# A change to a kernel

A Trainium2 kernel in raw Bass. Each change is traced through the code before it is run; then its result is given, and at the end why.

## The inputs

From the reference program:

~~~python
kernel_name = 'mk_gnn_ffn_d1_gnn_r32_de2da1'
~~~

The reference program's inputs, by name, type and shape:

~~~text
x: float32 [3125, 256]
src: int32 [53125]
dst: int32 [53125]
L0_gnn_W_proj1: float32 [256, 256]
L0_gnn_b_proj1: float32 [256]
L0_gnn_W_l1: float32 [256, 256]
L0_gnn_b_l1: float32 [256]
L0_gnn_W_r1: float32 [256, 256]
L0_gnn_W_proj2: float32 [256, 256]
L0_gnn_b_proj2: float32 [256]
L0_gnn_W_l2: float32 [256, 256]
L0_gnn_b_l2: float32 [256]
L0_gnn_W_r2: float32 [256, 256]
L0_ffn_W_fx: float32 [256, 512]
L0_ffn_b_fx: float32 [512]
L0_ffn_W_x: float32 [256, 512]
L0_ffn_b_x: float32 [512]
L0_ffn_W_slice: float32 [64, 64]
L0_ffn_b_slice: float32 [64]
L0_ffn_W_q: float32 [64, 64]
L0_ffn_W_k: float32 [64, 64]
L0_ffn_W_v: float32 [64, 64]
L0_ffn_W_out: float32 [512, 256]
L0_ffn_b_out: float32 [256]
L0_ffn_temperature: float32 [1, 8, 1, 1]
~~~

## The kernel

This version passes the check below. Parts that the changes do not touch are left out, as marked.

~~~python
from contextlib import ExitStack
import concourse.bass as bass
from concourse import mybir
ALU = mybir.AluOpType
ACT = mybir.ActivationFunctionType
AX_X = mybir.AxisListType.X
F32 = mybir.dt.float32
F16 = mybir.dt.float16
I32 = mybir.dt.int32
U32 = mybir.dt.uint32
P = 128
C = 256
KC = C // P
class Chain:
# ... lines 15 to 20 left out
    def loop(self, passes, per):
        self.done = passes * per
        self.start, self.per = self.n, per
    def end(self, passes):
        assert self.n == self.start + self.per, (self.n - self.start, self.per)
        self.n, self.done = self.start + passes * self.per, 0
def kernel_body(nc, x, src, dst, Wp1, bp1, Wl1, bl1, Wr1, Wp2, bp2, Wl2, bl2, Wr2,
# ... lines 28 to 32 left out
    T = N // TN
# ... lines 34 to 36 left out
    COARSE = 512
# ... lines 38 to 60 left out
    EARLY = T - 6
    EARLY_GROUPS = {n: [g for g in range(LEAD) if g * (T + 2 - EARLY) // LEAD == n - EARLY] for n in range(EARLY, T + 2)}
# ... lines 63 to 81 left out
    with ExitStack() as ctx:
# ... lines 83 to 129 left out
        base5 = r.take([TN, 5])
# ... lines 131 to 143 left out
        coarse_f = r.take([TN, COARSE])
        below5 = r.take([TN, 5])
# ... lines 146 to 158 left out
        junk5 = r.take([TN, 5, COARSE], F16)
# ... lines 160 to 274 left out
        x_loaded = [sem(f"x_loaded{i}") for i in range(2)]
        mv_ready, std_ready, xn_ready, h_ready = (sem(n) for n in ("mv_ready", "std_ready", "xn_ready", "h_ready"))
        x_turned, hT_ready, xpT_done, xpT_ready, xr_done, xr_ready, y_done, hi_ready, lo_ready = (
            [sem(f"{n}{k}") for k in range(2)] for n in (
                "x_turned", "hT_ready", "xpT_done", "xpT_ready", "xr_done", "xr_ready", "y_done", "hi_ready", "lo_ready"))
        xr_stored = [[sem(f"xr_stored{k}_{j}") for j in range(2)] for k in range(2)]
        y_half_stored = [sem(f"y_half_stored{j}") for j in range(2)]
        dve_steps, act_steps, pool_steps = sem("dve_steps"), sem("act_steps"), sem("pool_steps")
        agg_done, o_ready, sq_done, nrm_ready = ([sem(f"{n}{k}") for k in range(2)] for n in (
            "agg_done", "o_ready", "sq_done", "nrm_ready"))
        xr_loaded = [[sem(f"xr_loaded{k}_{j}") for j in range(CT)] for k in range(2)]
        res_loaded = [sem(f"res_loaded{j}") for j in range(CT)]
        w2_in = sem("w2_in")
        y_in2 = [sem(f"y_in{j}") for j in range(3)]
        x1_ready, stats2_ready = sem("x1_ready"), sem("stats2_ready")
        x1_stored = [sem(f"x1_stored{j}") for j in range(CT)]
        var2_ready, std2_ready, slice_w_in, mid_w_in, f_ones = (sem(n) for n in (
            "var2_ready", "std2_ready", "slice_w_in", "mid_w_in", "f_ones"))
        f_loaded = [sem(f"f_loaded{j}") for j in range(R)]
        f_xn_ready, f_xt_done, f_xT_ready, lg_done, sub_ready, exp_ready, rs_ready, fw_ready, s_done, wT_done, wT_ready = (
            sem(n) for n in ("f_xn_ready", "f_xt_done", "f_xT_ready", "lg_done", "sub_ready", "exp_ready", "rs_ready",
                             "fw_ready", "s_done", "wT_done", "wT_ready"))
        mid_pe, mid_dve, mid_act = sem("mid_pe"), sem("mid_dve"), sem("mid_act")
        out_in = [sem(f"out_in{j}") for j in range(2)]
        out_stored = [sem(f"out_stored{j}") for j in range(2)]
        w_st_ready, out_done, out_ready = sem("w_st_ready"), sem("out_done"), sem("out_ready")
        block = ctx.enter_context(nc.Block())
        LAST = T - 1
        @block.sync
        def _(sp):
            def load_x(t, par):
                sp.dma_start(x_in[:, par, :], x_t[bass.ds(t, 1)].rearrange("a p c -> p (a c)")).then_inc(x_loaded[par], 16)
            def store_xr(n, par):
                sp.wait_ge(xr_ready[0], n + 1)
                sp.dma_start(xr_dram[bass.ds(n, 1)].rearrange("a p c -> p (a c)"), xr_o[:, par, :]).then_inc(xr_stored[0][par], 16)
            def load_layer(Wp, Wr, Wl, bp, bl, done):
                for w, d in ((wp, Wp), (wr, Wr), (wl, Wl)):
                    sp.dma_start(w[:, :, :], d.rearrange("(k p) c -> p k c", p=P)).then_inc(done, 16)
                sp.dma_start(bias_p[:, :], bp.rearrange("(k p) -> p k", p=P), allow_slow_non_contiguous=True).then_inc(done, 16)
                sp.dma_start(bias_l[:, :], bl.rearrange("(a c) -> a c", a=1).to_broadcast([P, C])).then_inc(done, 16)
            sp.dma_start(rows, dst.rearrange("(p k) -> p k", k=ROW)).then_inc(rows_in, 16)
            load_x(0, 0)
            load_x(1, 1)
            load_layer(Wp1, Wr1, Wl1, bp1, bl1, weights_in)
            sp.dma_start(temp, temperature.rearrange("a h b c -> a (h b c)")).then_inc(fold_in, 16)
            sp.dma_start(wxT, W_xT).then_inc(fold_in, 16)
            sp.dma_start(wsl, W_slice).then_inc(fold_in, 16)
            sp.dma_start(bxT, b_xT).then_inc(fold_in, 16)
            sp.dma_start(bsl, b_slice.rearrange("(a g) -> a g", a=1)).then_inc(fold_in, 16)
            sp.wait_ge(xn_ready, 1)
            load_x(2, 0)
            sp.wait_ge(xn_ready, 2)
            load_x(3, 1)
            sp.wait_ge(xn_ready, 3)
            load_x(4, 0)
            store_xr(0, 0)
            def load_and_store(i, par):
                t, m = 2 * i + 6 - par, 2 * i + 2 - par
                sp.wait_ge(xn_ready, 2 * i + 5 - par)
                load_x(t, par)
                store_xr(m, par)
            with sp.Fori(0, 2) as i:
                load_and_store(i, 1)
                load_and_store(i, 0)
            sp.wait_ge(fold_ready, 2)
            sp.dma_start(wxs_dram, wxs_o).then_inc(fold_stored, 16)
            sp.dma_start(bxs_dram, bxs_o.rearrange("a h g -> a (h g)")).then_inc(fold_stored, 16)
            with sp.Fori(2, 5) as i:
                load_and_store(i, 1)
                load_and_store(i, 0)
            sp.wait_ge(cnt_rows_ready, 1)
            sp.dma_start(cnt_dram.rearrange("(p c) -> p c", c=T), cnt).then_inc(cnt_out, 16)
            with sp.Fori(5, (T - 5) // 2) as i:
                load_and_store(i, 1)
                load_and_store(i, 0)
            for m in range(T - 4, T):
                store_xr(m, m % 2)
            sp.wait_ge(cnt_out, 16)
            sp.dma_start(rcnt[0:TN, :], cnt_dram.rearrange("(t p) -> p t", p=TN), allow_slow_non_contiguous=True).then_inc(cnt_in, 16)
            def load_xr(k, n, j, first, chunk=0):
                if not first:
                    if k == 0:
                        sp.wait_ge(x_turned[1], n - CT + 1)
                    else:
                        sp.wait_ge(x1_stored[j], 16 * chunk)
                sp.dma_start(o_t[:, j, :], (xr_dram, xr2_dram)[k][bass.ds(n, 1)].rearrange("a p c -> p (a c)")).then_inc(xr_loaded[k][j], 16)
            sp.wait_ge(x_turned[0], T)
            sp.wait_ge(xn_ready, T)
            sp.wait_ge(xr_stored[0][0], 16 * (T // 2 + 1))
            sp.wait_ge(xr_stored[0][1], 16 * (T // 2))
            for j in range(CT):
                load_xr(0, j, j, True)
            sp.wait_ge(y_done[0], T)
            sp.wait_ge(xr_done[0], T)
            sp.wait_ge(xr_ready[0], T)
            sp.wait_ge(xpT_ready[0], T)
            load_layer(Wp2, Wr2, Wl2, bp2, bl2, w2_in)
            with sp.Fori(1, CH) as ch:
                for j in range(CT):
                    load_xr(0, CT * ch + j, j, False)
            load_xr(0, LAST, 0, False)
            sp.wait_ge(agg_done[0], T)
            y_all = xp_dram.rearrange("(t p) c -> p t c", p=TN)
            for piece in range(3):
                for j in range(2):
                    sp.wait_ge(y_half_stored[j], 16 * 4 * (piece + 1))
                sp.dma_start(y[0:TN, 8 * piece:8 * piece + 8, :], y_all[:, 8 * piece:8 * piece + 8, :]).then_inc(y_in2[piece], 16)
            def load_res(n, j, first):
                if not first:
                    sp.wait_ge(x1_ready, n - CT + 1)
                sp.dma_start(x_res[:, j, :], x_t[bass.ds(n, 1)].rearrange("a p c -> p (a c)")).then_inc(res_loaded[j], 16)
            for j in range(CT):
                load_res(j, j, True)
            sp.wait_ge(xr_stored[1][1], 16 * (T // 2))
            for j in range(1, CT):
                load_xr(1, j, j, True)
            sp.wait_ge(xr_stored[1][0], 16 * (T // 2 + 1))
            sp.wait_ge(x_turned[1], T)
            load_xr(1, 0, 0, True)
            with sp.Fori(1, CH) as ch:
                for j in range(CT):
                    load_xr(1, CT * ch + j, j, False, ch)
                    load_res(CT * ch + j, j, False)
            load_xr(1, LAST, 0, False, CH)
            load_res(LAST, 0, False)
            sp.wait_ge(agg_done[1], T)
            sp.wait_ge(fold_stored, 32)
            sp.dma_start(wxs, wxs_dram).then_inc(slice_w_in, 16)
            sp.dma_start(bxs, bxs_dram).then_inc(slice_w_in, 16)
            def load_f(t, j, first):
                if not first:
                    sp.wait_ge(f_xn_ready, t - R + 1)
                sp.dma_start(f_in[:, j, :], x1_dram[bass.ds(t, 1)].rearrange("a p c -> p (a c)")).then_inc(f_loaded[j], 16)
            for j in range(CT):
                sp.wait_ge(x1_stored[j], 16 * CH)
                load_f(j, j, True)
            sp.dma_start(wfx, W_fx.rearrange("(k p) c -> p k c", p=P)).then_inc(mid_w_in, 16)
            sp.dma_start(bfx, b_fx.rearrange("(a c) -> a c", a=1)).then_inc(mid_w_in, 16)
            for w, d in ((wq, W_q), (wk, W_k), (wv, W_v)):
                sp.dma_start(w, d).then_inc(mid_w_in, 16)
            sp.dma_start(wo, W_out.rearrange("(h d) c -> d h c", d=D)).then_inc(mid_w_in, 16)
            sp.dma_start(bo, b_out.rearrange("(a c) -> a c", a=1)).then_inc(mid_w_in, 16)
            with sp.Fori(1, CH) as ch:
# ... lines 418 to 428 left out
            with sp.Fori(0, (T - 3) // 2) as i:
# ... lines 430 to 432 left out
        def _(pool):
# ... lines 434 to 437 left out
            pool.iota(base5, [[D5, 5]], base=0, channel_multiplier=T, **small)
# ... lines 439 to 469 left out
            with pool.Else():
# ... lines 471 to 480 left out
                with pool.Fori(1, E // N) as s_:
# ... lines 482 to 485 left out
            def general_gathers(k):
                table = g_y_dram if k == 0 else xp_dram
                def sweep(s_):
# ... lines 489 to 498 left out
                    with pool.Fori(0, ROUNDS) as i:
# ... lines 500 to 505 left out
                with pool.Else():
# ... lines 507 to 510 left out
                    with pool.Fori(0, T // GT) as s_:
# ... lines 512 to 533 left out
            with pool.Fori(1, CH) as ch:
# ... lines 535 to 550 left out
            with pool.Fori(1, CH) as ch:
# ... lines 552 to 569 left out
            with pool.Fori(1, CH) as ch:
# ... lines 571 to 576 left out
            with pool.Fori(0, T // 2) as i:
                store_out(2 * i, 0)
                store_out(2 * i + 1, 1)
            store_out(LAST, 0)
            pool.wait_ge(out_stored[0], 16 * (T // 2 + 1))
            pool.wait_ge(out_stored[1], 16 * (T // 2))
        @block.tensor
        def _(pe):
            def turn(k, n, src):
                pe.wait_ge((xn_ready, h_ready)[k], n + 1)
                if not isinstance(n, int) or n >= 1:
                    pe.wait_ge(hT_ready[k], n)
                for kc in range(KC):
                    last = pe.transpose(ps[:, 4, kc * TN:(kc + 1) * TN], src[:, kc * P:(kc + 1) * P], ident[0:TN, 0:TN])
                last.then_inc(x_turned[k], 1)
            def project(k, n, par):
                pe.wait_ge(hT_ready[k], n + 1)
                if not isinstance(n, int) or n >= 1:
                    pe.wait_ge(xpT_ready[k], n)
                for mc in range(KC):
                    for kc in range(KC):
                        last = pe.matmul(ps[:, 5, mc * TN:(mc + 1) * TN], wp[:, kc, mc * P:(mc + 1) * P], hT[:, par, kc, :],
                                         start=(kc == 0), stop=(kc == 1))
                last.then_inc(xpT_done[k], 1)
                if not isinstance(n, int) or n >= 1:
                    pe.wait_ge(xr_ready[k], n)
                for kc in range(KC):
                    last = pe.matmul(ps[0:TN, 7, 0:C], hT[:, par, kc, :], wr[:, kc, :], start=(kc == 0), stop=(kc == 1))
                last.then_inc(xr_done[k], 1)
            def times_wl(k, n, par):
                pe.wait_ge(xpT_ready[k], n + 1)
                if not isinstance(n, int) or n >= 1:
                    pe.wait_ge(lo_ready[k], n)
                for kc in range(KC):
                    last = pe.matmul(ps[0:TN, 6, 0:C], xpT[:, par, kc, :], wl[:, kc, :], start=(kc == 0), stop=(kc == 1))
                last.then_inc(y_done[k], 1)
            def front(n, par):
                if not isinstance(n, int) or n < T:
                    turn(0, n, xn[:, par, :])
                if not isinstance(n, int) or n >= 2:
                    times_wl(0, n - 2, par)
                if not isinstance(n, int) or 1 <= n <= T:
                    project(0, n - 1, 1 - par)
            def count(g, q):
                q %= GC
                bank, slot = BANK[q], OH_SLOT[q]
                pe.wait_ge(oh_ready, g + 1)
                if not isinstance(g, int) or g >= BANK_AGE[q]:
                    pe.wait_ge(stored, g - BANK_AGE[q] + 1)
                for a in range(SUB):
                    last = pe.matmul(ps[:, bank, a * KEYS:(a + 1) * KEYS], oh_low[:, slot * 2 + a // 2, :, a % 2],
                                     oh_key[:, slot * 2 + a // 2, :, a % 2], start=True, stop=True)
                last.then_inc(built, 1)
            pe.wait_ge(consts, 3)
            pe.wait_ge(step_ready, 1)
            pe.matmul(ps[0:TN, 3, 0:1], step, ones[0:TN, 0:1], start=True, stop=True).then_inc(r0_done, 1)
            front(0, 0)
            pe.wait_ge(weights_in, 16 * 5)
            for n in range(1, 5):
                front(n, n % 2)
            pe.wait_ge(fold_in, 16 * 5)
            for kc in range(KC):
                for h in range(H):
                    last = pe.matmul(ps[:, kc, h * G:(h + 1) * G], wxT[:, h, kc * P:(kc + 1) * P], wsl, start=True, stop=True)
            for h in range(H):
                last = pe.matmul(ps[0:1, 2, h * G:(h + 1) * G], bxT[:, h:h + 1], wsl, start=True, stop=True)
            last.then_inc(fold_done, 1)
# ... lines 644 to 651 stand in the diff
                if i >= 3:
# ... lines 653 to 663 stand in the diff
            pe.wait_ge(covered_ready, 1)
            pe.wait_ge(tables_ready, 10)
            for n in range(EARLY, T + 2):
                front(n, n % 2)
                for g in EARLY_GROUPS[n]:
                    count(g, g)
            pe.wait_ge(lo_ready[0], T)
            pe.wait_ge(xr_ready[0], T)
            is_covered = pe.value_load(covered[0:1, 0:1], min_val=0, max_val=1)
            def sum_tile(k, ch, j, general, steps):
                n = CT * ch + j
                if not isinstance(n, int) or n >= 2:
                    pe.wait_ge(sq_done[k], n - 1)
                if k == 0 and not general:
                    pe.wait_ge(stored, GC * ch + -(-T * (j + 1) // SUB) if not isinstance(n, int) or n < LAST else GROUPS)
                if general:
                    pe.wait_ge(g_sum_in[j], 16 * (ch + 1 + k * (CH + (j == 0))))
                    pe.matmul(ps[0:TN, j % 2, :], ident[0:TN, 0:TN], g_ring[0:TN, j, :], start=True, stop=True).then_inc(agg_done[k], 1)
                for t in range(T):
                    if not general:
                        if k == 1 and isinstance(n, int) and n == 0:
                            if t == LAST:
                                pe.wait_ge(lo_ready[1], T)
                            elif t % 8 == 0:
                                pe.wait_ge(y_in2[t // 8], 16)
                        last = pe.matmul(ps[0:TN, j % 2, :], adj[0:TN, t, bass.ds(TN * n, TN)], y[0:TN, t, :],
                                         start=(t == 0), stop=(t == LAST))
                        if t == LAST:
                            last.then_inc(agg_done[k], 1)
                    steps(t)
            def layer_1(general):
                def chunk(ch, groups, nexts):
                    for j in range(CT):
                        def steps(t):
                            s = T * j + t
                            if s % SUB == 0 and s // SUB < groups:
                                count(GC * ch + LEAD + s // SUB, LEAD + s // SUB)
                            if nexts and t == TURN_AT:
                                turn(1, CT * (ch - 1) + j, o_t[:, j, :])
                            if nexts and t == PROJECT_AT:
                                project(1, CT * (ch - 1) + j, j % 2)
                            if nexts and t == WL_AT:
                                times_wl(1, CT * (ch - 1) + j, j % 2)
                        sum_tile(0, ch, j, general, steps)
                chunk(0, GC, False)
                pe.wait_ge(w2_in, 16 * 5)
                chunk(1, GC, True)
                with pe.Fori(2, CH - 1) as ch:
                    chunk(ch, GC, True)
                chunk(CH - 1, GROUPS - GC * (CH - 1) - LEAD, True)
                def next_step(p):
                    if p < CT:
                        turn(1, CT * (CH - 1) + p, o_t[:, p, :])
                    if 2 <= p:
                        times_wl(1, CT * (CH - 1) + p - 2, p % 2)
                    if 1 <= p <= CT:
                        project(1, CT * (CH - 1) + p - 1, (p - 1) % 2)
                def steps(t):
                    if t in LAST_AT:
                        next_step(LAST_AT.index(t))
                sum_tile(0, CH, 0, general, steps)
                for p in range(len(LAST_AT), CT + 2):
                    next_step(p)
                turn(1, LAST, o_t[:, 0, :])
                project(1, LAST, 0)
                times_wl(1, LAST, 0)
            def layer_2(general):
# ... lines 731 to 735 left out
                with pe.Fori(1, CH) as ch:
                    chunk(ch)
                chunk(CH, 1)
            def general_sweeps(k):
                def sweep(s_):
# ... lines 741 to 754 left out
                    with pe.Fori(1, ROUNDS - 1) as i:
# ... lines 756 to 760 left out
                with pe.Fori(1, T // GT) as s_:
# ... lines 762 to 802 left out
            def slice_pass(p, j, front=True, back=True):
                if front:
# ... lines 805 to 807 left out
                if front:
# ... lines 809 to 815 left out
            with pe.Fori(0, (T - 5) // R) as i:
                for j in range(R):
                    slice_pass(R * i + 3 + j, (3 + j) % R)
            for p in range(3 + (T - 5) // R * R, T + 2):
                slice_pass(p, p % R, front=p < T)
# ... lines 821 to 863 left out
                to = ps[(h % 2) * G:(h % 2 + 1) * G, 6 + k // 2, (k % 2) * C:(k % 2 + 1) * C]
                last = pe.matmul(to, osT[:, h * G:(h + 1) * G], wo[:, h, :], start=True, stop=h > 0)
                if h == 0:
                    pe.matmul(to, f_ones_row[:, 0:G], bo, start=False, stop=True)
            last.then_inc(mid_pe, 1)
            def outputs(t, par, first):
                pe.wait_ge(w_st_ready, t + 1)
                if not first:
                    pe.wait_ge(out_ready, t - 1)
                to = ps[0:TN, par, 0:C]
                for k in range(PAIRS):
                    last = pe.matmul(to, w_st[:, par, k, :], t_sb[:, k, :], start=(k == 0), stop=(k == PAIRS - 1))
                last.then_inc(out_done, 1)
            pe.wait_ge(mid_dve, 10)
            outputs(0, 0, True)
            outputs(1, 1, True)
            outputs(2, 0, False)
            with pe.Fori(0, (T - 3) // 2) as i:
                outputs(2 * i + 3, 1, False)
                outputs(2 * i + 4, 0, False)
        @block.scalar
        def _(act):
            def std_of(n, par):
                act.wait_ge(mv_ready, n + 1)
                act.activation(std[:, par:par + 1], mv[:, par, 1:2], ACT.Sqrt, bias=eps).then_inc(std_ready, 1)
            def turned_x(k, n, par):
                act.wait_ge(x_turned[k], n + 1)
                if not isinstance(n, int) or n >= 2:
                    act.wait_ge(xr_done[k], n - 1)
                act.activation(hT[:, par].rearrange("p k n -> p (k n)"), ps[:, 4, 0:KC * TN], ACT.Copy).then_inc(hT_ready[k], 1)
            def projected(k, n, par):
                act.wait_ge(xpT_done[k], n + 1)
                if not isinstance(n, int) or n >= 2:
                    act.wait_ge(y_done[k], n - 1)
                for mc in range(KC):
                    last = act.activation(xpT[:, par, mc, :], ps[:, 5, mc * TN:(mc + 1) * TN], ACT.Relu, bias=bias_p[:, mc:mc + 1])
                last.then_inc(xpT_ready[k], 1)
            def high(k, n, to):
                act.wait_ge(y_done[k], n + 1)
                act.activation(to, ps[0:TN, 6, 0:C], ACT.Copy).then_inc(hi_ready[k], 1)
            def table(i, at, to):
                act.wait_ge(turned, i + 1)
                act.activation(to[:, 0:Q].rearrange("e (p i) -> e i p", i=5)[:, i, :], ps[:, i % 3, at:at + TN],
                               ACT.Copy).then_inc(tables_ready, 1)
            def front(n, par):
                if not isinstance(n, int) or n < T:
                    turned_x(0, n, par)
                if not isinstance(n, int) or n >= 2:
                    high(0, n - 2, y[0:TN, bass.ds(n - 2, 1), 0:C].rearrange("p a c -> p (a c)"))
                if not isinstance(n, int) or 1 <= n <= T:
                    projected(0, n - 1, 1 - par)
                if not isinstance(n, int) or n + 2 < T:
                    std_of(n + 2, par)
            def store_counts(g, q):
                act.wait_ge(built, g + 1)
                if isinstance(g, int) and g == GROUPS - 1:
                    act.activation(adj[:, :, N - D5:N], ps[:, BANK[q % GC], 0:KEYS].rearrange("p (s d) -> p s d", s=T),
                                   ACT.Copy).then_inc(stored, 1)
                    return
                act.activation(adj[:, :, bass.ds(g * SUB * D5, SUB * D5)].rearrange("p s (q d) -> p q s d", q=SUB),
                               ps[:, BANK[q % GC], 0:SUB * KEYS].rearrange("p (q s d) -> p q s d", q=SUB, s=T),
                               ACT.Copy).then_inc(stored, 1)
            act.wait_ge(consts, 4)
# ... lines 927 to 942 stand in the diff
            act.wait_ge(rt_ready, 1)
            for n in range(EARLY, T + 2):
                front(n, n % 2)
                for g in EARLY_GROUPS[n]:
                    store_counts(g, g)
            def squares(k, n, j):
                act.wait_ge(o_ready[k], n + 1)
                act.activation(ps[0:TN, j % 2, 0:C], o_t[:, j, :], ACT.Square, accum_out=ss[:, j:j + 1]).then_inc(sq_done[k], 1)
            def norms(k, ch, tiles):
                act.wait_ge(sq_done[k], CT * ch + tiles)
                act.activation(nrm[:, 0:tiles], ss[:, 0:tiles], ACT.Sqrt).then_inc(nrm_ready[k], 1)
            def half_high(n, par, stores):
                if not isinstance(n, int) or n >= 2:
                    act.wait_ge(y_half_stored[par], 16 * stores)
                high(1, n, y_half[:, par, 0:C])
            def chunk(ch, groups, nexts):
                for j in range(CT):
                    for t in range(T):
                        s = T * j + t
                        if s % SUB == 0 and s // SUB < groups:
                            store_counts(GC * ch + LEAD + s // SUB, LEAD + s // SUB)
                        if t == 7 and j > 0:
                            squares(0, CT * ch + j - 1, j - 1)
                        if t == 7 and j == 0 and nexts:
                            squares(0, CT * ch - 1, CT - 1)
                            norms(0, ch - 1, CT)
                        if nexts and t == TURN_AT:
                            turned_x(1, CT * (ch - 1) + j, j % 2)
                        if nexts and t == PROJECT_AT:
                            projected(1, CT * (ch - 1) + j, j % 2)
                        if nexts and t == WL_AT:
                            half_high(CT * (ch - 1) + j, j % 2, 2 * (ch - 1) + j // 2)
            chunk(0, GC, False)
            act.wait_ge(xr_done[0], T)
            act.wait_ge(w2_in, 16 * 5)
            chunk(1, GC, True)
            with act.Fori(2, CH - 1) as ch:
                chunk(ch, GC, True)
            chunk(CH - 1, GROUPS - GC * (CH - 1) - LEAD, True)
            squares(0, CT * CH - 1, CT - 1)
            norms(0, CH - 1, CT)
            for p in range(CT + 2):
                n = CT * (CH - 1) + p
                if p < CT:
                    turned_x(1, n, p % 2)
                if 2 <= p:
                    half_high(n - 2, p % 2, (n - 2) // 2)
                if 1 <= p <= CT:
                    projected(1, n - 1, (p - 1) % 2)
                if p == 3:
                    squares(0, LAST, 0)
                    norms(0, CH, 1)
            turned_x(1, LAST, 0)
            projected(1, LAST, 0)
            act.wait_ge(agg_done[0], T)
            high(1, LAST, y[0:TN, LAST, 0:C])
            def chunk_2(ch, first=False):
                for j in range(CT):
                    if j > 0:
                        squares(1, CT * ch + j - 1, j - 1)
                    elif not first:
                        squares(1, CT * ch - 1, CT - 1)
                        norms(1, ch - 1, CT)
            chunk_2(0, True)
            with act.Fori(1, CH) as ch:
# ... lines 1008 to 1026 left out
            def slice_pass(p, j, front=True, back=True):
                if front:
# ... lines 1029 to 1031 left out
                if front:
# ... lines 1033 to 1037 left out
            with act.Fori(1, CH) as i:
                for j in range(R):
                    slice_pass(R * i + j, j)
            for p in range(CH * R, T + 2):
                slice_pass(p, p % R, front=p < T)
# ... lines 1043 to 1051 left out
        def _(dve):
# ... lines 1053 to 1064 left out
            def norm_x(n, par):
                dve.wait_ge(std_ready, n + 1)
                if later(n, 1):
                    dve.wait_ge(xn_ready, n)
                c.link(dve.reciprocal(rstd, std[:, par:par + 1]))
                if later(n, 2):
                    dve.wait_ge(x_turned[0], n - 1)
                dve.tensor_scalar(xn[:, par, :], x_in[:, par, :], mv[:, par, 0:1], rstd, ALU.subtract, ALU.mult).then_inc(xn_ready, 1)
            def low(k, n, half):
                dve.wait_ge(hi_ready[k], n + 1)
                dve.tensor_tensor(half[:, C:2 * C], ps[0:TN, 6, 0:C], half[:, 0:C], ALU.subtract).then_inc(lo_ready[k], 1)
            def add_bias(k, n, par, stores):
                dve.wait_ge(xr_done[k], n + 1)
                if later(n, 2):
                    dve.wait_ge(xr_stored[k][par], 16 * stores)
                dve.tensor_tensor(xr_o[:, par, :], ps[0:TN, 7, 0:C], bias_l[0:TN, :], ALU.add).then_inc(xr_ready[k], 1)
            def front(n, par, loads):
                if not isinstance(n, int) or n + 1 < T:
                    norm_x(n + 1, 1 - par)
                if not isinstance(n, int) or n + 2 < T:
                    row_stats_x(n + 2, par, loads)
                if later(n, 2):
                    low(0, n - 2, y[0:TN, bass.ds(n - 2, 1), :].rearrange("p a c -> p (a c)"))
                if not isinstance(n, int) or n + 2 < T:
                    row_moments(n + 2, par)
                if not isinstance(n, int) or 1 <= n <= T:
                    add_bias(0, n - 1, 1 - par, loads - 3 + par)
            def one_hots(g, q):
                q %= GC
                if later(g, OH_AGE[q]):
                    dve.wait_ge(built, g - OH_AGE[q] + 1)
                pairs = slice(OH_SLOT[q] * 2, OH_SLOT[q] * 2 + 2)
                tile0 = g * SUB
                to = [P, 2, P, 2], [P, 2, KEYS, 2]
                one = [tab[:, bass.ds(tile0, SUB)].rearrange("p (a k) -> p a k", k=2).unsqueeze(2).to_broadcast(shape)
                       for tab, shape in zip((low_t, key_t), to)]
                dve.tensor_tensor(oh_low[:, pairs], iota_low.unsqueeze(1).to_broadcast(to[0]), one[0], ALU.is_equal)
                dve.tensor_tensor(oh_key[:, pairs], iota_key.unsqueeze(1).to_broadcast(to[1]), one[1], ALU.is_equal).then_inc(oh_ready, 1)
            dve.wait_ge(consts, 2)
            dve.wait_ge(rows_in, 16)
            c.link(dve.tensor_copy(rowmax, rows[:, ROW - 1:ROW]))
            dve.tensor_scalar(step, thr, rowmax, None, ALU.is_gt).then_inc(step_ready, 1)
            row_stats_x(0, 0, 1)
            row_moments(0, 0)
            dve.wait_ge(r0_done, 1)
            c.link(dve.tensor_scalar(r0, ps[0:TN, 3, 0:1], float(TN - 1), None, ALU.min))
            dve.tensor_copy(r0_i, r0).then_inc(r0_ready, 1)
            norm_x(0, 0)
            row_stats_x(1, 1, 1)
            row_moments(1, 1)
            dve.wait_ge(weights_in, 16 * 5)
            front(0, 0, 2)
            front(1, 1, 2)
            dve.wait_ge(row_in, 16)
            c.link(dve.tensor_copy(picked_f, picked))
            c.link(dve.tensor_scalar(junk[:, 0:ROW], picked_f, own[:, 0:1], None, ALU.is_lt, ALU.add, accum_out=below))
            c.link(dve.scalar_tensor_tensor(out=start, in0=r0, scalar=float(ROW), in1=below, op0=ALU.mult, op1=ALU.add))
            c.link(dve.tensor_scalar(start_c, start, float(E - COARSE), None, ALU.min))
            dve.tensor_copy(start_i, start_c).then_inc(start_ready, 1)
            front(2, 0, 3)
            front(3, 1, 3)
            dve.wait_ge(fold_in, 16 * 5)
            c.link(dve.tensor_scalar(rtemp, temp, 0.1, 5.0, ALU.max, ALU.min))
            c.link(dve.reciprocal(rtemp, rtemp))
# ... lines 1129 to 1141 stand in the diff
            dve.tensor_copy(rtemp_all, ps[:, 3, :]).then_inc(rt_ready, 1)
            dve.wait_ge(rt_ready, 1)
            for kc in range(KC):
                last = dve.tensor_tensor(wxs_o[:, kc, :], ps[:, kc, :], rtemp_all, ALU.mult)
            last.then_inc(fold_ready, 1)
            c.link(dve.tensor_tensor(bxs_t, ps[0:1, 2, :].rearrange("p (h g) -> p h g", h=H),
                                     bsl.unsqueeze(1).to_broadcast([1, H, G]), ALU.add))
            dve.tensor_tensor(bxs_o, bxs_t, rtemp_row, ALU.mult).then_inc(fold_ready, 1)
            with dve.Fori(0, 2) as i:
                c.loop(i, 4)
                front(2 * i + 6, 0, i + 5)
                front(2 * i + 7, 1, i + 5)
            c.end(2)
            for i in range(5):
                dve.wait_ge(win_in[i], 32)
            dve.tensor_scalar(hi_i, win_s, 1.0 / TN, -0.496, ALU.mult, ALU.add)
# ... lines 1158 to 1190 stand in the diff
            dve.wait_ge(rcnt_ready, 1)
            is_covered = dve.value_load(covered[0:1, 0:1], min_val=0, max_val=1)
            def general_one_hots(k):
                def sweep(s_):
                    chunk, rel = (T // GT) * k + s_, (T // GT + 1) * k + s_
                    def group(i, slot):
                        kk = RG * i + slot
                        dve.wait_ge(g_rel_ready, rel + 1)
                        dve.wait_ge(g_free, ROW * chunk + kk + 1)
                        dve.tensor_scalar(g_oh[:, slot, :], g_iota, g_rel[:, bass.ds(kk, 1)], None, ALU.is_equal).then_inc(g_oh_ready, 1)
                    with dve.Fori(0, ROUNDS) as i:
                        for slot in range(RG):
                            group(i, slot)
                    dve.wait_ge(g_oh_ready, ROW * chunk + ROW)
                    dve.tensor_scalar(g_rel, g_rel, -float(GT * TN), None, ALU.add).then_inc(g_rel_ready, 1)
                    dve.wait_ge(g_swept, chunk + 1)
                    if not isinstance(chunk, int) or chunk > 0:
                        dve.wait_ge(g_sum_out, 16 * chunk)
                    dve.tensor_copy(g_sum, ps[0:TN, 0:GT, :]).then_inc(g_sum_ready, 1)
                if k:
                    dve.wait_ge(g_rel_ready, T // GT + 1)
                    dve.wait_ge(stored, GROUPS)
                    dve.wait_ge(g_tables_in, 64)
                    dve.tensor_copy(g_dst, g_dst_i).then_inc(g_dst_ready, 1)
                    dve.wait_ge(g_dst_ready, 1)
                    dve.wait_ge(g_iota_ready, 2)
                dve.tensor_copy(g_rel, g_dst).then_inc(g_rel_ready, 1)
                sweep(0)
                with dve.Fori(1, T // GT) as s_:
                    sweep(s_)
            with dve.If(is_covered == 1):
                dve.nop()
            with dve.Else():
                g = Chain(dve, g_steps)
                dve.wait_ge(g_tables_in, 32)
                g.link(dve.tensor_copy(g_dst, g_dst_i))
                dve.wait_ge(g_node_ready, 1)
                g.link(dve.memset(g_cnt, 0.0))
                with dve.Fori(0, E // N) as s_:
                    g.loop(s_, T + 1)
                    dve.wait_ge(g_all_in, 16 * s_ + 16)
                    dve.tensor_copy(g_all, g_all_i).then_inc(g_all_used, 1)
                    dve.wait_ge(g_all_used, s_ + 1)
                    for t in range(T):
                        g.link(dve.tensor_scalar(g_eq, g_all, g_node[:, t:t + 1], None, ALU.is_equal, ALU.add,
                                                 accum_out=g_part[:, t:t + 1]))
                    g.link(dve.tensor_tensor(g_cnt, g_cnt, g_part, ALU.add))
                g.end(E // N)
                g.link(dve.tensor_scalar(g_cnt, g_cnt, 1.0, None, ALU.max))
                g.link(dve.reciprocal(rcnt[0:TN, :], g_cnt))
                dve.wait_ge(g_iota_ready, 1)
                general_one_hots(0)
            dve.nop()
            def combine(k, ch, j, n):
                dve.wait_ge(agg_done[k], n + 1)
                dve.wait_ge(xr_loaded[k][j], 16 * (ch + 1))
                for half in range(KC):
                    last = dve.scalar_tensor_tensor(out=o_t[:, j, :], in0=ps[0:TN, j % 2, half * C:(half + 1) * C],
                                                    scalar=rcnt[0:TN, bass.ds(n, 1)], in1=o_t[:, j, :],
                                                    op0=ALU.mult, op1=ALU.add)
                    if half == 0:
                        c.link(last)
                last.then_inc(o_ready[k], 1)
            def finish(k, ch, tiles):
# ... lines 1255 to 1257 left out
                for j in range(tiles):
                    if k == 0:
                        dve.tensor_scalar(o_t[:, j, :], o_t[:, j, :], inv[:, j:j + 1], 0.0, ALU.mult, ALU.max).then_inc(h_ready, 1)
                    else:
                        dve.wait_ge(res_loaded[j], 16 * (ch + 1))
                        dve.scalar_tensor_tensor(out=o_t[:, j, :], in0=o_t[:, j, :], scalar=inv[:, j:j + 1], in1=x_res[:, j, :],
                                                 op0=ALU.mult, op1=ALU.add).then_inc(x1_ready, 1)
# ... lines 1265 to 1294 left out
            with dve.Fori(2, CH - 1) as ch:
                c.loop(ch - 2, CT + 2)
                chunk(ch, GC, True)
            c.end(CH - 3)
# ... lines 1299 to 1327 left out
            with dve.Fori(1, CH) as ch:
                c.loop(ch - 1, CT + 2)
                chunk_2(ch)
            c.end(CH - 1)
# ... lines 1332 to 1338 left out
            c.link(dve.tensor_tensor(mean2, s2[:, :, 1], s2[:, :, 4], ALU.add))
            c.link(dve.tensor_tensor(half2, s2[:, :, 1], s2[:, :, 4], ALU.subtract))
            c.link(dve.tensor_tensor(var2, s2[:, :, 2], s2[:, :, 5], ALU.add))
            c.link(dve.tensor_scalar(mean2, mean2, 0.5, None, ALU.mult))
            c.link(dve.tensor_tensor(half2, half2, half2, ALU.mult))
            c.link(dve.tensor_scalar(var2, var2, 1.0 / C, EPS_LN, ALU.mult, ALU.add))
            dve.scalar_tensor_tensor(out=var2, in0=half2, scalar=0.25, in1=var2, op0=ALU.mult, op1=ALU.add).then_inc(var2_ready, 1)
# ... lines 1346 to 1361 left out
            def sums(t, j):
                e = f_e[:, j, :].rearrange("p (h g) -> p h g", h=H)
                dve.wait_ge(exp_ready, t + 1)
                c.link(dve.tensor_reduce(f_sm[:, j, :], e, AX_X, ALU.add))
# ... lines 1366 to 1374 left out
            with dve.Fori(1, CH) as i:
                c.loop(i - 1, 2 * R)
# ... lines 1377 to 1380 left out
            c.end(CH - 1)
# ... lines 1382 to 1384 left out
            c.link(dve.tensor_scalar(sn_e, ps[:, 0:PAIRS, C], EPS_SLICE, None, ALU.add))
# ... lines 1386 to 1401 left out
            c.link(dve.tensor_reduce(a_s, a_e, AX_X, ALU.add))
# ... lines 1403 to 1415 left out
            def finish(t, par, stores, loads):
# ... lines 1417 to 1420 left out
                dve.tensor_tensor(y_o[:, par, :], ps[0:TN, par, 0:C], y_in[:, par, :], ALU.add).then_inc(out_ready, 1)
# ... lines 1422 to 1427 left out
            with dve.Fori(0, (T - 3) // 2) as i:
# ... lines 1429 to 1458 left out
~~~

## The check

Each version is built for the chip and then run in the instruction-level simulator with its race detector on. The run must end, and the outputs must be finite and agree with the reference within bounds. A version can fail by a data race, a semaphore race, a deadlock, NaN or inf, wrong values, a read of memory that it has not written, or a refusal by the build. The simulator fills memory that was never written with NaN and refuses most reads of bytes that still belong to an earlier tile.

## Change 1, to the kernel above

~~~diff
--- before.py
+++ after.py
@@ -644,8 +644,11 @@
             pe.wait_ge(rt_row, 1)
             pe.wait_ge(r0_ready, 1)
             pe.matmul(ps[:, 3, :], ones[0:1, :], rtemp_row.rearrange("a h g -> a (h g)"), start=True, stop=True).then_inc(rt_done, 1)
-            for n in range(5, 11):
-                front(n, n % 2)
+            front(5, 1)
+            with pe.Fori(0, 3) as i:
+                front(2 * i + 6, 0)
+                front(2 * i + 7, 1)
+            front(12, 0)
             pe.wait_ge(fold_ready, 2)
             pe.wait_ge(keys_ready, 1)
             for i in range(5):
@@ -653,11 +656,8 @@
                     pe.wait_ge(tables_ready, 2 * (i - 2))
                 pe.transpose(ps[:, i % 3, 0:TN], key_f[:, i, :], ident[0:TN, 0:TN])
                 pe.transpose(ps[:, i % 3, P:P + TN], low_f[:, i, :], ident[0:TN, 0:TN]).then_inc(turned, 1)
-            front(11, 1)
-            front(12, 0)
-            with pe.Fori(0, (EARLY - 13) // 2) as i:
-                front(2 * i + 13, 1)
-                front(2 * i + 14, 0)
+                front(13 + i, (13 + i) % 2)
+            front(18, 0)
             pe.wait_ge(rt_ready, 1)
             pe.wait_ge(cnt_rows_ready, 1)
             pe.matmul(ps[0:1, 3, 0:1], cnt_row, ones[0:TN, 0:1], start=True, stop=True).then_inc(total_done, 1)
@@ -927,16 +927,16 @@
             act.wait_ge(weights_in, 16 * 5)
             std_of(0, 0)
             std_of(1, 1)
-            for n in range(11):
+            for n in range(3):
                 front(n, n % 2)
+            with act.Fori(0, 5) as i:
+                front(2 * i + 3, 1)
+                front(2 * i + 4, 0)
             for i in range(5):
                 table(i, 0, key_t)
+                front(13 + i, (13 + i) % 2)
                 table(i, P, low_t)
-            front(11, 1)
-            front(12, 0)
-            with act.Fori(0, (EARLY - 13) // 2) as i:
-                front(2 * i + 13, 1)
-                front(2 * i + 14, 0)
+            front(18, 0)
             act.wait_ge(cnt_out, 16)
             act.wait_ge(fold_stored, 32)
             act.wait_ge(total_done, 1)
@@ -1129,13 +1129,16 @@
             dve.tensor_copy(rtemp_row, rtemp.unsqueeze(2).to_broadcast([1, H, G])).then_inc(rt_row, 1)
             dve.wait_ge(coarse_in, 16)
             c.link(dve.tensor_copy(coarse_f, coarse))
-            for i in range(5):
+            for i in range(2):
+                last = dve.tensor_scalar(junk5[:, i], coarse_f, base5[:, i:i + 1], None, ALU.is_lt, ALU.add,
+                                         accum_out=below5[:, i:i + 1])
+            front(4, 0, 4)
+            for i in range(2, 5):
                 last = dve.tensor_scalar(junk5[:, i], coarse_f, base5[:, i:i + 1], None, ALU.is_lt, ALU.add,
                                          accum_out=below5[:, i:i + 1])
             c.link(last)
             c.link(dve.tensor_scalar(start5, below5, start_c, float(E - WIN), ALU.add, ALU.min))
             dve.tensor_copy(start5_i[:, :, 0], start5).then_inc(fine_ready, 1)
-            front(4, 0, 4)
             front(5, 1, 4)
             dve.wait_ge(fold_done, 1)
             dve.wait_ge(rt_done, 1)
@@ -1158,33 +1161,29 @@
             c.link(dve.tensor_copy(win_f, win_d))
             dve.scalar_tensor_tensor(out=low_f, in0=hi_i, scalar=-float(TN), in1=win_s, op0=ALU.mult, op1=ALU.add)
             c.link(dve.tensor_tensor(dl, win_f, base5.unsqueeze(2).to_broadcast([TN, 5, WIN]), ALU.subtract))
+            front(10, 0, 7)
             dve.tensor_scalar(ge0, dl, 0.0, None, ALU.is_ge)
             c.link(dve.scalar_tensor_tensor(out=pair_f, in0=hi_i, scalar=float(D5), in1=dl, op0=ALU.mult, op1=ALU.add))
             c.link(dve.scalar_tensor_tensor(out=valid, in0=dl, scalar=float(D5), in1=ge0, op0=ALU.is_lt, op1=ALU.mult))
             dve.scalar_tensor_tensor(out=key_f, in0=pair_f, scalar=1.0, in1=valid, op0=ALU.add, op1=ALU.mult).then_inc(keys_ready, 1)
-            front(10, 0, 7)
-            front(11, 1, 7)
             for i in range(5):
+                front(11 + i, (11 + i) % 2, (13 + i) // 2 + 1)
                 for d in range(D5):
                     col = D5 * i + d
                     last = dve.tensor_scalar(junk25[:, col, :], win_f[:, i], own[:, col:col + 1], None, ALU.is_equal, ALU.add,
                                              accum_out=cnt[:, col:col + 1])
             c.link(last)
             dve.tensor_reduce(cnt_row, cnt, AX_X, ALU.add).then_inc(cnt_rows_ready, 1)
-            front(12, 0, 8)
-            with dve.Fori(0, (EARLY - 13) // 2) as i:
-                c.loop(i, 4)
-                front(2 * i + 13, 1, i + 8)
-                front(2 * i + 14, 0, i + 9)
-            c.end((EARLY - 13) // 2)
+            for n in range(16, EARLY):
+                front(n, n % 2, (n + 2) // 2 + 1)
             dve.wait_ge(total_done, 1)
             dve.tensor_scalar(covered[0:1, 0:1], ps[0:1, 3, 0:1], float(E), None, ALU.is_equal).then_inc(covered_ready, 1)
             dve.wait_ge(consts, 4)
             dve.wait_ge(tables_ready, 10)
             for n in range(EARLY, T + 2):
-                front(n, n % 2, (n + 2) // 2 + 1)
                 for g in EARLY_GROUPS[n]:
                     one_hots(g, g)
+                front(n, n % 2, (n + 2) // 2 + 1)
             dve.wait_ge(cnt_in, 16)
             c.link(dve.tensor_scalar(rcnt[0:TN, :], rcnt[0:TN, :], 1.0, None, ALU.max))
             dve.reciprocal(rcnt[0:TN, :], rcnt[0:TN, :]).then_inc(rcnt_ready, 1)
~~~

### Trace

1. Hunks, in order.
 - PE, fronts 5 to 12: unrolled 5..10 becomes `front(5, 1)`, a `Fori(0, 3)` for 6..11, then `front(12, 0)`, all before `fold_ready` and `keys_ready`. Banks 4 to 7.
 - PE, turning of tables: fronts 13..17 now sit between the transposes into banks 0 to 2; `front(18, 0)` follows.
 - ACT: fronts 0..2, a loop for 3..12, then `table(i, 0)`, `front(13 + i)`, `table(i, P)`, then front 18.
 - DVE, coarse pass: `front(4, 0, 4)` moves between two and three of the `junk5` instructions.
 - DVE, keys and counts: front 10 moves ahead of `ge0`; fronts 11..15 go into the `cnt` loop; 16..18 are unrolled; the chain loop goes.
 - DVE, early groups: `one_hots` come before `front(n)`.
 - SP is not touched.

2. Sizes. `y` is fetched in three pieces of 8 tiles plus LAST, so T = 25 and LAST = 24. EARLY = 19, and the old loop covered (19 - 13) // 2 = 3 pairs, that is 13..18. New PE order: 5, 6..11, 12, 13..17, 18. New ACT order: 0..2, 3..12, 13..17, 18. New DVE order: 4, 5, 6..9, 10, 11..15, 16..18. Every front occurs once on each engine. The parities agree: `13 + i` and `11 + i` use `% 2`, and the loops alternate correctly.

3. Load counts passed on DVE. `front(11 + i, ..., (13 + i) // 2 + 1)`: i = 0 gives 7, as the old `front(11, 1, 7)`; i = 1 gives 8, as the old `front(12, 0, 8)`; i = 2 gives 8, matching the old loop's first trip `i + 8`. For n = 16, (18) // 2 + 1 = 10; the old trip i = 1 for 14 + 2 = 16 gave 1 + 9 = 10. The counts hold.

4. Does PE's new position of fronts 11 and 12 form a cycle with `keys_ready`? PE front 12 needs `xn_ready` >= 13, `lo_ready[0]` >= 10 and `xr_ready[0]` >= 11, all from DVE front 11. DVE front 11 stands after `key_f ... then_inc(keys_ready, 1)` and needs only `x_turned[0]` >= 11, `hi_ready[0]` >= 10 and `xr_done[0]` >= 11, from PE and ACT front 11. ACT has front 11 in its loop, ahead of any `table`. No cycle there.

5. PSUM banks 0 to 2 during the transposes. The i = 3 transpose rewrites bank 0 after `tables_ready` >= 2, which comes from both `table(0, ...)` reads. The second stands after ACT front 13, which needs PE front 13; PE issues that at i = 0, before i = 3. Banks 0 to 2 of the fold are released by `pe.wait_ge(fold_ready, 2)`, still ahead of the first transpose. Bank use is ordered.

6. DVE front 4 inside the coarse pass. It needs PE and ACT front 4, both issued without a wait on `fine_ready`. SP's early part needs DVE front 5 for `store_xr(4)` through `xr_ready[0]` >= 5, then waits `fold_ready` 2. DVE front 5 stands before the fold arithmetic, so that pair is satisfied.

7. Now the x tiles. The inputs for DVE front n include `row_stats_x(n + 2, par, loads)`, so front n consumes tile n + 2. Which SP instruction loads each tile, and behind which wait? Before the loops SP loads tiles 0..4. `Fori(0, 2)` has t = 2i + 5 and 2i + 6: tiles 5..8. After `sp.wait_ge(fold_ready, 2)`, `Fori(2, 5)` loads 9, 10, 11, 12, 13, 14. Then comes `sp.wait_ge(cnt_rows_ready, 1)`, and only then `Fori(5, (T - 5) // 2)`, whose first trip loads tile 15.

8. Who raises `cnt_rows_ready`? Only `dve.tensor_reduce(cnt_row, cnt, ...)` after the `for i in range(5)` loop. In the old order DVE had run fronts up to 11 by then, consuming tiles up to 13. In the new order the loop contains fronts 11, 12, 13, 14 and 15.
 - i = 0: front 11 needs tile 13, which is loaded after `xn_ready` >= 12, supplied by DVE front 10.
 - i = 1: front 12 needs tile 14, loaded after `xn_ready` >= 13 from DVE front 11. It arrives.
 - i = 2: front 13 with loads = 8 needs tile 15, the eighth odd tile (1, 3, 5, 7, 9, 11, 13, 15), so `x_loaded[1]` = 128.

9. Is there another way to 128 on `x_loaded[1]`? Its only increments are in `load_x`, on SP. At the `cnt_rows_ready` wait, the odd tiles loaded are 1..13: seven, 112. SP cannot pass until DVE finishes the loop, and DVE cannot leave front 13 until tile 15 lands. The body of `row_stats_x` is left out, but `loads` is a count of loads by parity, `norm_x` carries no wait on `x_loaded`, and no printed DVE line waits for it, so the wait sits in the omitted helper. That is a closed cycle: DVE waits `x_loaded[1]` >= 128, SP waits `cnt_rows_ready` >= 1.

10. Could a different engine release SP? `cnt_rows_ready` is also waited for by PE ahead of `total_done`, but PE never increments it. PE would stop soon after too: front 14 wants `xn_ready` >= 15. DVE front 13 does issue `norm_x(14)` before the statistics, so PE may get slightly further, but it starves for `lo_ready[0]` and `xr_ready[0]`. ACT front 13 stops at `std_of(15)`, which needs `mv_ready` >= 16.

11. Early groups. `one_hots(g)` ahead of DVE front n waits for `built` of an older group. PE's count of it may wait for `stored`, which ACT issues after its front n, and that front needs DVE `mv_ready` n + 3 while n + 2 < 25. A cycle would need OH_AGE plus BANK_AGE to be smaller than the groups of one n. LEAD and the age tables are left out, so this stays undecided and comes later than front 13 anyway.

12. Weighing. Banks, counts, parities and the table interleave close. The x-load cycle depends on no schedule: SP's program order puts tile 15 behind `cnt_rows_ready`, and DVE's new order puts `cnt_rows_ready` behind use of tile 15. No race is met sooner in the printed lines, since each earlier front keeps its waits. The forecast is that the run stops in DVE front 13, with SP held on `cnt_rows_ready`: a deadlock.

Verdict before the run: it deadlocks (chance of passing: 3 in 100).

### Result

The version deadlocked.

~~~text
DeadlockException: Deadlock detected!
simulate(): machine quiescent with 16 timeline(s) still parked — deadlock:
  Core 0: DVE waits for SP, SP waits for DVE.
  The program has branches, so an instruction said to be still to come may never run.
  Core 0: DVE is stuck at I-7958 (EventSemaphore, just before kernel.py:1062): x_loaded1 (Sem160) is 112 and must be >= 128. SP I-184 (DMACopy, kernel.py:306) would add 16, but comes 5 instructions after I-167, where SP is stuck.
  Core 0: SP is stuck at I-167 (DMACopy, kernel.py:346): cnt_rows_ready (Sem129) is 0 and must be >= 1. DVE I-8017 (TensorReduce, kernel.py:1176) would add 1, but comes 44 instructions after I-7958, where DVE is stuck.
  Core 0: PE is stuck at I-1350 (Matmult, kernel.py:611): lo_ready0 (Sem181) is 11 and must be >= 12. DVE I-7962 (TensorTensor, kernel.py:1075) would add 1, but comes 3 instructions after I-7958, where DVE is stuck; 13 more instructions would add to it.
  Core 0: ACT is stuck at I-6593 (Activation, kernel.py:888): mv_ready (Sem
~~~

## Trying a fix

Steps 7 to 9 found this fault: `x_loaded1` at 112 is the seven odd tiles 1 to 13, and 128 needs tile 15, behind SP's wait on `cnt_rows_ready`. DVE front 15 needs tile 17, so two more trips must precede that wait.

~~~diff
--- before.py
+++ after.py
@@ -340,10 +340,10 @@
             sp.dma_start(wxs_dram, wxs_o).then_inc(fold_stored, 16)
             sp.dma_start(bxs_dram, bxs_o.rearrange("a h g -> a (h g)")).then_inc(fold_stored, 16)
-            with sp.Fori(2, 5) as i:
+            with sp.Fori(2, 7) as i:
                 load_and_store(i, 1)
                 load_and_store(i, 0)
             sp.wait_ge(cnt_rows_ready, 1)
             sp.dma_start(cnt_dram.rearrange("(p c) -> p c", c=T), cnt).then_inc(cnt_out, 16)
-            with sp.Fori(5, (T - 5) // 2) as i:
+            with sp.Fori(7, (T - 5) // 2) as i:
                 load_and_store(i, 1)
                 load_and_store(i, 0)
~~~

Trips 5 and 6 load tiles 15 to 18 and store 11 to 14. Their largest needs, `xn_ready` 17 and `xr_ready[0]` 15, come from DVE front 15, ahead of `cnt_rows_ready`, so no reverse cycle forms. The second loop covers tiles 19 to 24. ACT waits for `cnt_out` only after front 18. The remaining risk is the early `one_hots` order, which rests on omitted ages and was hidden by this stop. Chance of passing: 85 in 100.

The patched version passed the check.

The run confirms that the four moved tiles end the deadlock and that no second fault shows in the simulator; the patched version was not run on a chip. The patch cures the fault. It gives up an earlier `cnt_dram` store, which now stands behind tiles 15 to 18 and the stores of 11 to 14. DVE could instead run fronts 13 to 15 after the reduction, at the cost of part of the change.

## Why change 1 failed

SP and DVE each run in program order, so two waits whose increments each stand behind the other's wait can never be met; this rule comes from the code. Before the change, front 11 was the last one ahead of the reduction, and SP had issued its input before stopping.

On a chip these are real waits that nothing can satisfy, which the Trainium skill's page "Debugging Trainium Hangs" lists as a cause of a hang.

The trace in hindsight. The forecast before the first run was right. Steps 7 to 9 decided it, and the message confirms the wait for 128 on `x_loaded1`. It puts that wait just before line 1062, among the left-out lines above `norm_x`, which fits the omitted `row_stats_x` but does not name it.

Step 4 is false in "needs only `x_turned[0]` >= 11, `hi_ready[0]` >= 10 and `xr_done[0]` >= 11": `norm_x(12)` also waits for `std_ready` 13, and front 11 needs tile 13 and an `xr_stored` count. Its "from PE and ACT front 11" is also false for `x_turned[0]`: PE front 10 already raises it to 11. Neither slip changes the conclusion of step 4.

Step 11 left the `one_hots` order undecided because the age tables are left out. The patched version keeps that order and passed, so it does not deadlock in the simulator.

To carry over. When pipelined steps are moved ahead of an increment on one engine, list every increment that those steps wait for, from loads, stores and other engines alike. Check that none of them stands behind a wait that only the moved-over increment can meet, directly or through another engine.
